# A change to a kernel

A Trainium2 kernel in raw Bass. Each change is traced through the code before it is run; then its result is given, and at the end why.

## The inputs

The reference program's inputs, by name, type and shape:

~~~text
x: float32 [8, 512, 256]
ctx_1024: float32 [8, 1024, 256]
mask_BxSxS2_bk0: bool [8, 512, 1024]
L0_xattn_w_q: float32 [256, 256]
L0_xattn_w_k: float32 [256, 256]
L0_xattn_w_v: float32 [256, 256]
L0_xattn_w_o: float32 [256, 256]
L0_ffn_w_router: float32 [256]
L0_ffn_W_qkv: float32 [768, 256]
L0_ffn_W_out: float32 [256, 256]
L0_ffn_g1: float32 [256]
L0_ffn_g2: float32 [256]
L0_ffn_W1: float32 [682, 256]
L0_ffn_W2: float32 [682, 256]
L0_ffn_W3: float32 [256, 682]
~~~

## The kernel

This version passes the check below. Parts that the changes do not touch are left out, as marked.

~~~python
from contextlib import ExitStack
import concourse.bass as bass
from concourse import mybir
P = 128
B = 8
S = 512
SK = 1024
D = 256
H = 16
HD = D // H
KC = D // P
QT = S // P
KT = SK // P
M2 = 2
H8 = H // M2
G = 4
HG = H // G
NPAIR = 6
K_PART = [0, 0, 0, 1, 1, 2]
Q_PART = [0, 1, 2, 0, 1, 0]
K_RUNS = [(0, 0, 3, 1), (1, 3, 2, 1), (2, 5, 1, 1)]
Q_RUNS = [(0, 0, 2, 3), (0, 5, 1, 1), (1, 1, 2, 3), (2, 2, 1, 1)]
N_RUNS = len(K_RUNS) + len(Q_RUNS)
ROW_MASK = NPAIR * HD
ROW_MAX = ROW_MASK + 1
ROWS = ROW_MAX + 3
CAP = 128
DFF = 682
FT = 6
BIG = 2.0 ** 30
SAFE = 60.0
LN_EPS = 1e-5
RMS_EPS = 1e-6
# ... lines 34 to 37 left out
ALU = mybir.AluOpType
ACT = mybir.ActivationFunctionType
AX = mybir.AxisListType
def take(eng, sem, n=1):
    eng.wait_ge(sem, n)
    eng.sem_inc(sem, -n)
def program(nc, io, out):
    dram = lambda name, shape, dt: nc.dram_tensor(name, shape, dt, kind="Internal").ap()
# ... lines 46 to 49 left out
    with ExitStack() as top:
        sb = lambda name, shape, dt=F32: top.enter_context(nc.sbuf_tensor(name, shape, dt))
        bank = [top.enter_context(nc.psum_tensor(f"bank{i}", [P, 512], F32)) for i in range(4, 8)]
        pair_bank = [top.enter_context(nc.psum_tensor(f"pair_bank{i}", [P, 2, 512], F32)) for i in range(2)]
# ... lines 54 to 61 left out
def project_phase(nc, top, io, ks_dram, qs_dram, v_dram, banks, ident, flags, flags_i, ones3):
    with ExitStack() as ctx:
        sb = lambda name, shape, dt=F32: ctx.enter_context(nc.sbuf_tensor(name, shape, dt))
        sem = lambda name: top.enter_context(nc.semaphore(name))
# ... lines 66 to 116 left out
        USE = {"k00": 0, "k01": 1, "k10": 2, "k11": 3, "v0": 4, "v1": 5, "v2": 6, "v3": 7,
# ... lines 118 to 121 left out
        def part(i, kind, m, half, j):
            return parts_q[i][m][:, j, :] if kind == "q" else parts_k[i][m][:, j, half * 512:(half + 1) * 512]
# ... lines 124 to 126 left out
            def weights(w, src, s):
                sp.dma_start(w[:], src.rearrange("(c p) n -> p c n", p=P)).then_inc(s, 16)
            def load(b, i):
                take(sp, ctx_free)
                sp.dma_start(ctx_sb[i][:], io["ctxT"][b].rearrange("(c p) k -> p c k", p=P)).then_inc(ctx_in[i], 16)
                take(sp, x_free)
                sp.dma_start(x_sb[i][:], io["x"][b].rearrange("(t p) d -> p t d", p=P)).then_inc(x_in[i], 16)
                take(sp, mask_free)
                sp.dma_start(mask_u8[i][:], io["mask"][b].rearrange("(t p) k -> p t k", p=P)).then_inc(mask_in[i], 16)
            def store_parts(b, i, m, parts, dst, runs):
                blocks = dst[b, m, 0:ROW_MASK].rearrange("(r d) h k -> (d h) r k", d=HD)
                for j, r0, n, step in runs:
                    src = parts[:, j, :].unsqueeze(1)
                    sp.dma_start(blocks[:, r0:r0 + (n - 1) * step + 1:step, :],
                                 src.broadcast_to([P, n, src.shape[2]])).then_inc(parts_stored[i], 16)
# ... lines 142 to 203 left out
                    def head_part(n):
                        kind, m, half = qk_tiles[n]
                        take(act, qk_ready)
                        nc.scalar.activation(part(i, kind, m, half, 0), tile_bank(kind, m, half), ACT.Copy
                                             ).then_inc(head_part_ready, 1)
                    def middle_part(n):
                        kind, m, half = qk_tiles[n]
                        take(act, rest_ready)
                        nc.scalar.activation(part(i, kind, m, half, 1), rest[n % 3][:], ACT.Copy).then_inc(mid_ready, 1)
                    def mask_sum(t):
                        nc.scalar.activation(mask_bf[:, t], mask_u8[i][:, t], ACT.Copy, accum_out=masked[:, t:t + 1])
# ... lines 215 to 227 left out
                    def v_tiles(n):
                        take(act, v_ready)
                        nc.scalar.activation(v_sb[:, 2 * n:2 * n + 2, :], banks[USE[f"v{n}"]], ACT.Copy
                                             ).then_inc(bank_free[USE[f"v{n}"]], 1)
# ... lines 232 to 273 left out
                    def rest_and_max(n):
                        kind, m, half = qk_tiles[n]
                        take(dve, head_part_ready)
                        take(dve, rest_used)
                        nc.vector.tensor_tensor(rest[n % 3][:], tile_bank(kind, m, half), part(i, kind, m, half, 0),
                                                ALU.subtract).then_inc(rest_ready, 1)
                        nc.vector.tensor_reduce(absmax[:, n:n + 1], tile_bank(kind, m, half), op=ALU.max, axis=AX.X,
                                                apply_absolute_value=True).then_inc(tile_free(kind, m, half), 1)
# ... lines 282 to 335 left out
            def use_bank(name):
                take(pe, bank_free[USE[name]])
                return banks[USE[name]]
            with pe.Fori(0, B // 2) as bb:
                for i in range(2):
                    def project(kind, m, half):
                        w, src = (wq, xnT) if kind == "q" else (wk, ctx_sb[i])
                        dst = use_bank(f"q{m}" if kind == "q" else f"k{m}{half}")
                        for kc in range(KC):
                            last = nc.tensor.matmul(dst, w[:, kc, m * P:(m + 1) * P],
                                                    src[:, kc, half * 512:(half + 1) * 512],
                                                    start=(kc == 0), stop=(kc == KC - 1))
                            if kind == "q" and m == 0 and kc == 0:
                                last.then_inc(maskbf_free, 1)
                        last.then_inc(qk_ready, 1)
# ... lines 351 to 391 left out
def maximum_phase(nc, top, io, ks_dram, qs_dram, mask_dram, pair_bank, bank, ident, flags_i):
    with ExitStack() as ctx:
        sb = lambda name, shape, dt=F32: ctx.enter_context(nc.sbuf_tensor(name, shape, dt))
        sem = lambda name: top.enter_context(nc.semaphore(name))
# ... lines 396 to 491 left out
def main_phase(nc, top, io, out, ks_dram, qs_dram, v_dram, mask_dram, pair_bank, bank, ident, flags_i, ones3):
    o_bank, misc = bank[0:2], bank[2:4]
    with ExitStack() as ctx:
        sb = lambda name, shape, dt=F32: ctx.enter_context(nc.sbuf_tensor(name, shape, dt))
        sem = lambda name: top.enter_context(nc.semaphore(name))
# ... lines 497 to 509 left out
        wout = sb("wout", [P, G, D])
        w1, w2 = (sb(n, [P, KC, FT * P]) for n in ("w1", "w2"))
        w3 = sb("w3", [P, FT, D])
        wr_b, g1_b, g2_b = (sb(n, [P, D]) for n in ("wr_b", "g1_b", "g2_b"))
        iota_r = sb("iota_r", [P, CAP])
        before = sb("before", [P, QT, S], BF16)
# ... lines 516 to 574 left out
        N_W = 1 + 1 + 4 + 1 + 1 + 2 + 3
        @block.sync
        def _(sp):
            general = sp.value_load(flags_i[0:1, 0:1], min_val=0, max_val=1)
            def load_group(b, g):
                m, h0 = g // (G // M2), (g % (G // M2)) * HG
                take(sp, group_free)
                sp.dma_start(ks[0:ROW_MAX, g], ks_dram[b, m, 0:ROW_MAX, h0:h0 + HG, :]).then_inc(group_in[g], 16)
                sp.dma_start(qs[0:ROWS, g], qs_dram[b, m, :, h0:h0 + HG, :]).then_inc(group_in[g], 16)
                take(sp, v_in_free)
                src = v_dram[b].rearrange("(t p) n -> p t n", p=P)[:, :, g * HG * HD:(g + 1) * HG * HD]
                sp.dma_start(v_in_sb[g % 2][:], src).then_inc(v_in[g % 2], 16)
            def compact(g):
                if g == 0:
                    take(sp, ot_free)
                take(sp, opad_ready)
                r0 = (g % 2) * HG * HD
                for j in range(HG):
                    sp.dma_start(o_t[r0 + HD * j:r0 + HD * (j + 1), g // 2], o_pad[32 * j:32 * j + HD, g]
                                 ).then_inc(ot_ready, 16)
            def load_mask(b):
                with sp.If(general == 1):
                    take(sp, maskfix_free)
                    sp.dma_start(mask_fix[:], mask_dram[b].rearrange("(t p) k -> p t k", p=P)).then_inc(maskfix_in, 16)
            def load_x(b):
                take(sp, xres_free)
                sp.dma_start(x1[:], io["x"][b].rearrange("(t p) d -> p t d", p=P)).then_inc(xres_in, 16)
            def store(b):
                take(sp, out_ready)
                sp.dma_start(out[b].rearrange("(t p) d -> p t d", p=P), out_sb[:]).then_inc(out_stored, 16)
# ... lines 605 to 612 left out
            for j in range(HG):
                sp.dma_start(wout[32 * j:32 * j + HD], wout_rows[j]).then_inc(w_in, 16)
            sp.dma_start(w1[:, :, 0:DFF], io["w1T"].rearrange("(c p) n -> p c n", p=P)).then_inc(w_in, 16)
            sp.dma_start(w2[:, :, 0:DFF], io["w2T"].rearrange("(c p) n -> p c n", p=P)).then_inc(w_in, 16)
            full = DFF // P
# ... lines 618 to 650 left out
        def _(pool):
            def spread_v(g):
                take(pool, v_in[g % 2], 16)
                take(pool, va_free)
                nc.gpsimd.tensor_copy(va[:, :, g, :, 0:HD], v_in_sb[g % 2][:].rearrange("p t (h d) -> p t h d", h=HG)
                                      ).then_inc(va_ready, 1)
                pool.drain().then_inc(v_in_free, 1)
            nc.gpsimd.memset(va[:].rearrange("p t g h c -> p (t g h) c")[:, :, HD:32], 1.0)
            nc.gpsimd.memset(v_s[:, :, HD:32], 1.0)
            nc.gpsimd.memset(wout[:], 0.0)
            nc.gpsimd.memset(w1[:, :, DFF:], 0.0)
            nc.gpsimd.memset(w2[:, :, DFF:], 0.0)
            nc.gpsimd.memset(w3[:, DFF // P], 0.0)
# ... lines 664 to 684 left out
            def rms(col):
                take(pool, ms_ready)
                nc.gpsimd.tensor_scalar(ms[:, col + 1:col + 2], ms[:, col:col + 1], 1.0 / D, RMS_EPS, ALU.mult, ALU.add)
                pool.drain()
                nc.gpsimd.tensor_tensor(ms[:, col:col + 1], ms[:, col + 1:col + 2], neg_half[:, 0:1], ALU.pow
                                        ).then_inc(rms_ready, 1)
            def norm():
                take(pool, var2_ready)
                nc.gpsimd.tensor_scalar(veps[:], mv[:, :, 1], LN_EPS, None, ALU.add)
                pool.drain()
                nc.gpsimd.tensor_tensor(rstd[:], veps[:], neg_half[:], ALU.pow).then_inc(rstd2_ready, 1)
            def make_base():
                take(pool, y_ready)
                take(pool, base_free)
                nc.gpsimd.tensor_tensor(base[:], x1[:], y[:], ALU.add).then_inc(base_ready, 1)
                pool.drain().then_inc(xres_free, 1)
            def batch(first, last):
                norm()
                spread_v(3)
                rms(0)
                if not first:
                    rms(2)
                if not last:
                    spread_v(0)
                    spread_v(1)
                make_base()
                if not last:
                    spread_v(2)
# ... lines 713 to 723 left out
        def act_step(act, s):
            for pr in range(2):
                take(act, s_ready[pr])
                nc.scalar.activation(probs[s % 2][:, 2 * pr:2 * pr + 2, :], pair_bank[pr][:], ACT.Exp,
                                     scale=HD ** -0.5).then_inc(s_read[pr], 1)
        def act_ffn(act, stage):
            if stage == "selT":
                take(act, selT_ready)
                nc.scalar.activation(sel_t[:], misc[1][:], ACT.Copy).then_inc(misc_free[1], 1)
                act.drain().then_inc(selT_sb, 1)
            elif stage == "spread":
                take(act, spread_ready)
                nc.scalar.activation(all_scores[:], misc[1][:], ACT.Copy).then_inc(misc_free[1], 1)
                act.drain().then_inc(all_ready, 1)
            elif stage == "hid2T":
                take(act, hid2T_ready)
                nc.scalar.activation(hid_t[:], misc[1][:, 0:KC * CAP].rearrange("p (c k) -> p c k", c=KC), ACT.Copy
                                     ).then_inc(misc_free[1], 1)
                act.drain().then_inc(hid2T_sb, 1)
            elif stage == "hidT":
                take(act, hidT_ready)
                nc.scalar.activation(hid_t[:], misc[1][:, 0:KC * CAP].rearrange("p (c k) -> p c k", c=KC), ACT.Copy
                                     ).then_inc(misc_free[1], 1)
                act.drain().then_inc(hidT_sb, 1)
            elif stage == "qv":
                take(act, qv_ready)
                nc.scalar.activation(q_t[:], misc[1][:, 0:KC * CAP].rearrange("p (c k) -> p c k", c=KC), ACT.Copy)
                nc.scalar.activation(v_s[:, :, 0:HD], misc[1][:, D:2 * D].rearrange("p (h d) -> p h d", h=H), ACT.Copy).then_inc(misc_free[1], 1)
                act.drain().then_inc(qv_sb, 1)
            elif stage == "exp":
                take(act, scm_ready)
                nc.scalar.activation(sc[:], sc[:], ACT.Exp, scale=HD ** -0.5).then_inc(p_ready, 1)
            elif stage.startswith("pT"):
# ... lines 757 to 760 left out
                if n == 3:
                    act.drain().then_inc(pT_sb, 1)
            elif stage in ("u0", "u1"):
                r = int(stage[1])
                take(act, u_ready)
                take(act, sig_used)
                nc.scalar.activation(sig[r][:], misc[0][:, 0:3 * P], ACT.Exp, scale=-1.0)
                nc.scalar.activation(up[r][:], misc[0][:, 0:3 * P], ACT.Copy).then_inc(misc_free[0], 1)
            elif stage in ("w0", "w1"):
                r = int(stage[1])
                take(act, w_ready)
# ... lines 772 to 775 left out
        def _(act):
            def batch(parts):
                for s in range(G * KT):
                    act_step(act, s)
                    for part, stage, at in ACT_SLOT:
                        if at == s and part in parts:
                            act_ffn(act, stage)
            batch("")
            batch("A")
            with act.Fori(2, B) as b:
                batch("AB")
            for stage in ACT_END:
                act_ffn(act, stage)
        def normalised(dve, dst, src, free):
            nc.vector.tensor_copy(o_sb[:], src[:]).then_inc(free, 1)
            dve.drain()
            nc.vector.transpose(den[:], o_sb[:])
            dve.drain()
            nc.vector.reciprocal(inv[:], den[:].rearrange("p (c r) -> p c r", r=32)[:, :, HD])
            dve.drain()
            nc.vector.tensor_copy(den[:].rearrange("p (c r) -> p c r", r=32), inv[:].unsqueeze(2).broadcast_to([P, S // 32, 32]))
            dve.drain()
            nc.vector.transpose(den_rows[:], den[:])
            dve.drain()
            return nc.vector.tensor_tensor(dst, o_sb[:], den_rows[:], ALU.mult)
        def group_end(dve, g):
            dve.drain()
            take(dve, o_ready)
            dve.sem_inc(group_free, 1)
            dve.sem_inc(va_free, 1)
            normalised(dve, o_pad[:, g], o_bank[g % 2], o_free).then_inc(opad_ready, 1)
        def square_sum(dve, src, col):
            nc.vector.scalar_tensor_tensor(out=prod, in0=src, scalar=1.0, in1=src, op0=ALU.mult, op1=ALU.mult,
                                           accum_out=ms[:, col:col + 1])
            dve.drain().then_inc(ms_ready, 1)
# ... lines 811 to 937 left out
            def batch(parts):
                for part, stage in DVE_ORDER:
                    if part == "group":
                        group_end(dve, stage)
                    elif part in parts:
                        dve_ffn(dve, stage)
            batch("")
            take(dve, consts)
            batch("A")
            with dve.Fori(2, B) as b:
                batch("AB")
            for stage in DVE_END:
                dve_ffn(dve, stage)
        def scores(pe, s, general, first):
            g, t = s // KT, s % KT
            if t == 0:
                take(pe, group_in[g], 32)
            if general and s == 0:
                if not first:
                    take(pe, s_read[0])
                    take(pe, s_read[1])
                    pe.sem_inc(maskfix_free, 1)
                take(pe, maskfix_in, 16)
            for pr in range(2):
                if s > 0 or (not first and not general):
                    take(pe, s_read[pr])
                for e in range(2):
                    j = 2 * pr + e
                    last = nc.tensor.matmul(pair_bank[pr][:, e], ks[0:ROWS, g, j, t * P:(t + 1) * P],
                                            qs[0:ROWS, g, j, :], start=True, stop=not general)
                    if general:
                        for n in range(QT):
                            last = nc.tensor.matmul(pair_bank[pr][:, e, n * P:(n + 1) * P],
                                                    mask_fix[:, n, t * P:(t + 1) * P], lower[:],
                                                    start=False, stop=(n == QT - 1))
                last.then_inc(s_ready[pr], 1)
        def values(pe, s):
            g, t = s // KT, s % KT
            if t == 0:
                take(pe, va_ready)
                take(pe, o_free)
            for j in range(HG):
                last = nc.tensor.matmul(o_bank[g % 2][32 * j:32 * j + 32], va[:, t, g, j], probs[s % 2][:, j],
                                        start=(t == 0), stop=(t == KT - 1))
            if t == KT - 1:
                last.then_inc(o_ready, 1)
        def pe_attention(pe, parts, general, first=False):
            for s in range(G * KT):
                scores(pe, s, general, first)
                if s > 0 or not first:
                    values(pe, (s - 1) % (G * KT))
                for part, stage, at in PE_SLOT:
                    if at == s and part in parts:
                        pe_ffn(pe, stage)
        def transposes(dst, srcs):
            for n, src in enumerate(srcs):
                last = nc.tensor.transpose(dst[:, n * P:(n + 1) * P], src, ident[:])
            return last
        def product(dst, pairs):
            for n, (a, c) in enumerate(pairs):
                last = nc.tensor.matmul(dst, a, c, start=(n == 0), stop=(n == len(pairs) - 1))
            return last
        def pe_ffn(pe, stage):
            if stage in ("wo0", "wo1", "wo2", "wo3"):
                t = int(stage[2])
                pr, e = t // 2, t % 2
                if t == 0:
                    take(pe, ot_ready, 16 * G * HG)
                if e == 0:
                    take(pe, misc_free[pr])
                last = product(misc[pr][:, e * D:(e + 1) * D], [(o_t[:, c, t * P:(t + 1) * P], wo[:, c]) for c in range(KC)])
                if e == 1:
                    last.then_inc(wo_ready, 1)
            elif stage == "spread":
                take(pe, score_ready)
                take(pe, misc_free[1])
                transposes(misc[1], [score[:, t:t + 1].broadcast_to([P, P]) for t in range(QT)]).then_inc(spread_ready, 1)
            elif stage == "gather":
                take(pe, sel_ready)
                take(pe, misc_free[1])
                product(misc[1][:, 0:D], [(sel[:, t], y[:, t]) for t in range(QT)]).then_inc(gather_ready, 1)
            elif stage == "selT":
                take(pe, misc_free[1])
                transposes(misc[1], [sel[:, t] for t in range(QT)]).then_inc(selT_ready, 1)
            elif stage == "hid2T":
                take(pe, hid2_ready)
                take(pe, misc_free[1])
                transposes(misc[1], [x_keep[:, c * P:(c + 1) * P] for c in range(KC)]).then_inc(hid2T_ready, 1)
            elif stage == "hidT":
                take(pe, hid_ready)
                take(pe, misc_free[1])
                transposes(misc[1], [hid[:, c * P:(c + 1) * P] for c in range(KC)]).then_inc(hidT_ready, 1)
            elif stage == "q":
                take(pe, hidT_sb)
                take(pe, misc_free[1])
                for n in range(2):
                    product(misc[1][:, n * CAP:(n + 1) * CAP],
                            [(wqkv[:, c, n * P:(n + 1) * P], hid_t[:, c]) for c in range(KC)])
            elif stage == "v":
                product(misc[1][:, D:2 * D], [(hid_t[:, c], wqkv[:, c, 2 * D:3 * D]) for c in range(KC)]
                        ).then_inc(qv_ready, 1)
            elif stage in ("k0", "k1"):
                n = int(stage[1])
                if n == 0:
                    take(pe, misc_free[0])
                last = product(misc[0][:, n * CAP:(n + 1) * CAP],
                               [(wqkv[:, c, D + n * P:D + (n + 1) * P], hid_t[:, c]) for c in range(KC)])
                if n == 1:
                    last.then_inc(k_ready, 1)
            elif stage in ("sc0", "sc1"):
                m = int(stage[2])
                if m == 0:
                    take(pe, kb_ready)
                    take(pe, qv_sb)
                for e in range(2):
                    take(pe, misc_free[e])
                    nc.tensor.matmul(misc[e][:], q_t[:, m], k_block[:, m, 4 * e:4 * e + 4, :], start=True, stop=True
                                     ).then_inc(sc_ready, 1)
            elif stage in ("pT0", "pT1"):
                m = int(stage[2])
                if m == 0:
                    take(pe, p_ready)
                for e in range(2):
                    take(pe, misc_free[e])
                    h0 = 8 * m + 4 * e
                    transposes(misc[e], [sc[:, h] for h in range(h0, h0 + 4)]).then_inc(pT_ready, 1)
            elif stage in ("pv0", "pv1"):
                r = int(stage[2])
                if r == 0:
                    take(pe, pT_sb)
                    take(pe, misc_free[0])
                for g in range(2 * r, 2 * r + 2):
                    for j in range(HG):
                        last = nc.tensor.matmul(misc[0][32 * j:32 * j + 32, g * CAP:(g + 1) * CAP], v_s[:, HG * g + j],
                                                p_t[:, HG * g + j], start=True, stop=True)
                if r == 1:
                    last.then_inc(pv_ready, 1)
            elif stage.startswith("wout"):
                g = int(stage[4])
                if g == 0:
                    take(pe, os_ready)
                    take(pe, misc_free[0])
                last = nc.tensor.matmul(misc[0][:, 0:D], os_t[:, g], wout[:, g], start=(g == 0), stop=(g == G - 1))
                if g == G - 1:
                    last.then_inc(att_ready, 1)
            elif stage in ("u0", "u1", "w0", "w1a", "w1b"):
                r = int(stage[1])
                if stage == "u0":
                    take(pe, hid2T_sb)
                w, i, ready = (w1, 0, u_ready) if stage[0] == "u" else (w2, 1, w_ready)
                tiles = {"w1a": (0, 1), "w1b": (2,)}.get(stage, (0, 1, 2))
                if 0 in tiles:
                    take(pe, misc_free[i])
                for f in tiles:
                    last = product(misc[i][:, f * P:(f + 1) * P],
                                   [(w[:, c, (3 * r + f) * P:(3 * r + f + 1) * P], hid_t[:, c]) for c in range(KC)])
                if 2 in tiles:
                    last.then_inc(ready, 1)
            elif stage in ("down0", "down1"):
                r = int(stage[4])
                take(pe, gate_ready)
                if r == 0:
                    take(pe, misc_free[0])
                for f in range(3 * r, 3 * r + 3):
                    last = nc.tensor.matmul(misc[0][:, 0:D], gate[:, f], w3[:, f], start=(f == 0), stop=(f == FT - 1))
                if r == 1:
                    last.then_inc(ff_ready, 1)
            elif stage in ("scat1", "scat0"):
                pr = int(stage[4])
                if pr == 1:
                    take(pe, delta_ready)
                    take(pe, selT_sb)
                take(pe, misc_free[pr])
                for e in range(2):
                    t = 2 * pr + e
                    last = nc.tensor.matmul(misc[pr][:, e * D:(e + 1) * D], sel_t[:, t * P:(t + 1) * P], att[:],
                                            start=True, stop=True)
                last.then_inc(scat_ready, 1)
        @block.tensor
        def _(pe):
            in_general = pe.value_load(flags_i[0:1, 0:1], min_val=0, max_val=1)
            pe.wait_ge(rows_set, 16)
            take(pe, lower_set)
            def batches(general):
                pe_attention(pe, "", general, first=True)
                pe.wait_ge(w_in, 16 * N_W)
                pe_attention(pe, "A", general)
                with pe.Fori(2, B) as b:
                    pe_attention(pe, "AB", general)
                take(pe, s_read[0])
                take(pe, s_read[1])
                values(pe, G * KT - 1)
            with pe.If(in_general == 1):
                batches(True)
            with pe.Else():
                batches(False)
            for stage in PE_END:
                pe_ffn(pe, stage)
PE_SLOT = [("B", "pv0", 1), ("B", "pv1", 1), ("B", "selT", 2), ("A", "wo0", 3), ("A", "wo1", 4), ("A", "wo2", 5),
           ("A", "wo3", 6), ("B", "wout0", 7), ("B", "wout1", 8), ("A", "spread", 9), ("B", "wout2", 10),
           ("B", "wout3", 11), ("A", "gather", 13), ("A", "hidT", 15), ("A", "q", 16), ("A", "v", 17), ("A", "k0", 18), ("A", "k1", 18),
           ("B", "hid2T", 18), ("B", "u0", 19), ("B", "w0", 20), ("B", "u1", 21), ("B", "w1a", 22), ("B", "w1b", 23),
           ("A", "sc0", 24), ("A", "sc1", 25), ("B", "down0", 26), ("B", "down1", 27),
           ("B", "scat1", 28), ("B", "scat0", 29), ("A", "pT0", 30), ("A", "pT1", 31)]
ACT_SLOT = [("B", "selT", 2), ("A", "spread", 9), ("A", "hidT", 15), ("A", "qv", 17),
            ("B", "hid2T", 18), ("B", "u0", 19), ("B", "w0", 20), ("B", "u1", 21), ("B", "w1", 23), ("A", "exp", 28),
            ("A", "pT0", 30), ("A", "pT1", 30), ("A", "pT2", 31), ("A", "pT3", 31)]
DVE_ORDER = [("B", "base"), ("B", "os"), ("A", "x1"), ("A", "y"), ("A", "rank"), ("A", "hid"), ("group", 0),
             ("B", "hid2"), ("A", "k_block"), ("group", 1), ("B", "gate0"), ("B", "gate1"), ("A", "softmax"),
             ("B", "delta"), ("group", 2), ("B", "out"), ("A", "keep"), ("group", 3)]
PE_END = ["pv0", "pv1", "selT", "wo0", "wo1", "wo2", "wo3", "wout0", "wout1", "spread", "wout2", "wout3", "gather",
          "hidT", "q", "v", "k0", "k1", "hid2T", "sc0", "sc1", "u0", "w0", "u1", "w1a", "w1b", "pT0", "pT1", "pv0", "pv1",
          "down0", "down1", "scat1", "scat0", "wout0", "wout1", "wout2", "wout3", "selT", "hid2T",
          "u0", "w0", "u1", "w1a", "w1b", "down0", "down1", "scat1", "scat0"]
ACT_END = ["selT", "spread", "hidT", "qv", "hid2T", "u0", "w0", "u1", "w1", "exp", "pT0", "pT1", "pT2", "pT3",
           "selT", "hid2T", "u0", "w0", "u1", "w1"]
DVE_END = ["base", "os", "x1", "y", "rank", "hid", "hid2", "k_block", "softmax", "gate0", "gate1", "keep", "os",
           "delta", "out", "hid2", "base", "gate0", "gate1", "delta", "out"]
def kernel(**inputs):
    import numpy as np
    import concourse.bacc as bacc
    from concourse import mybir
    from concourse.bass_utils import run_bass_kernel_spmd
    c = np.ascontiguousarray
    a = {k: np.asarray(v) for k, v in inputs.items()}
    def head_minor(w):
        return c(w.reshape(M2, H8, HD, D).transpose(0, 2, 1, 3).reshape(D, D).T)
    arrays = {
        "x": c(a["x"]),
        "ctxT": c(a["ctx_1024"].transpose(0, 2, 1)),
        "mask": c(a["mask_BxSxS2_bk0"]),
        "wqT": head_minor(a["L0_xattn_w_q"]),
        "wkT": head_minor(a["L0_xattn_w_k"]),
        "wvT": c(a["L0_xattn_w_v"].T),
        "woT": c(a["L0_xattn_w_o"].T),
        "w_router": c(a["L0_ffn_w_router"]),
        "wqkvT": c(a["L0_ffn_W_qkv"].T),
        "woutT": c(a["L0_ffn_W_out"].T),
        "g1": c(a["L0_ffn_g1"]),
        "g2": c(a["L0_ffn_g2"]),
        "w1T": c(a["L0_ffn_W1"].T),
        "w2T": c(a["L0_ffn_W2"].T),
        "w3T": c(a["L0_ffn_W3"].T),
    }
    nc = bacc.Bacc("TRN2", target_bir_lowering=False, num_devices=1)
    io = {n: nc.dram_tensor(f"in_{n}", v.shape, mybir.dt.from_np(v.dtype), kind="ExternalInput").ap()
          for n, v in arrays.items()}
    out = nc.dram_tensor("out_dram", (B, S, D), mybir.dt.float32, kind="ExternalOutput").ap()
    program(nc, io, out)
    r = run_bass_kernel_spmd(nc, [{f"in_{n}": v for n, v in arrays.items()}], core_ids=[0])
    return r.results[0]["out_dram"]
~~~

## The check

Each version is built for the chip and then run in the instruction-level simulator with its race detector on. The run must end, and the outputs must be finite and agree with the reference within bounds. A version can fail by a data race, a semaphore race, a deadlock, NaN or inf, wrong values, a read of memory that it has not written, or a refusal by the build. The simulator fills memory that was never written with NaN and refuses most reads of bytes that still belong to an earlier tile.

## Change 1, to the kernel above

~~~diff
--- before.py
+++ after.py
@@ -1136,12 +1136,12 @@
 PE_SLOT = [("B", "pv0", 1), ("B", "pv1", 1), ("B", "selT", 2), ("A", "wo0", 3), ("A", "wo1", 4), ("A", "wo2", 5),
            ("A", "wo3", 6), ("B", "wout0", 7), ("B", "wout1", 8), ("A", "spread", 9), ("B", "wout2", 10),
            ("B", "wout3", 11), ("A", "gather", 13), ("A", "hidT", 15), ("A", "q", 16), ("A", "v", 17), ("A", "k0", 18), ("A", "k1", 18),
-           ("B", "hid2T", 18), ("B", "u0", 19), ("B", "w0", 20), ("B", "u1", 21), ("B", "w1a", 22), ("B", "w1b", 23),
+           ("B", "hid2T", 18), ("B", "u0", 19), ("B", "w0", 20), ("B", "u1", 21), ("B", "w1a", 22), ("B", "w1b", 22),
            ("A", "sc0", 24), ("A", "sc1", 25), ("B", "down0", 26), ("B", "down1", 27),
            ("B", "scat1", 28), ("B", "scat0", 29), ("A", "pT0", 30), ("A", "pT1", 31)]
-ACT_SLOT = [("B", "selT", 2), ("A", "spread", 9), ("A", "hidT", 15), ("A", "qv", 17),
-            ("B", "hid2T", 18), ("B", "u0", 19), ("B", "w0", 20), ("B", "u1", 21), ("B", "w1", 23), ("A", "exp", 28),
-            ("A", "pT0", 30), ("A", "pT1", 30), ("A", "pT2", 31), ("A", "pT3", 31)]
+ACT_SLOT = [("B", "pT3", 0), ("B", "selT", 2), ("A", "spread", 9), ("A", "hidT", 15), ("A", "qv", 17),
+            ("B", "hid2T", 18), ("B", "u0", 19), ("B", "w0", 20), ("B", "u1", 21), ("B", "w1", 22), ("A", "exp", 28),
+            ("A", "pT0", 30), ("A", "pT1", 30), ("A", "pT2", 31)]
 DVE_ORDER = [("B", "base"), ("B", "os"), ("A", "x1"), ("A", "y"), ("A", "rank"), ("A", "hid"), ("group", 0),
              ("B", "hid2"), ("A", "k_block"), ("group", 1), ("B", "gate0"), ("B", "gate1"), ("A", "softmax"),
              ("B", "delta"), ("group", 2), ("B", "out"), ("A", "keep"), ("group", 3)]
@@ -1149,7 +1149,7 @@
           "hidT", "q", "v", "k0", "k1", "hid2T", "sc0", "sc1", "u0", "w0", "u1", "w1a", "w1b", "pT0", "pT1", "pv0", "pv1",
           "down0", "down1", "scat1", "scat0", "wout0", "wout1", "wout2", "wout3", "selT", "hid2T",
           "u0", "w0", "u1", "w1a", "w1b", "down0", "down1", "scat1", "scat0"]
-ACT_END = ["selT", "spread", "hidT", "qv", "hid2T", "u0", "w0", "u1", "w1", "exp", "pT0", "pT1", "pT2", "pT3",
+ACT_END = ["pT3", "selT", "spread", "hidT", "qv", "hid2T", "u0", "w0", "u1", "w1", "exp", "pT0", "pT1", "pT2", "pT3",
            "selT", "hid2T", "u0", "w0", "u1", "w1"]
 DVE_END = ["base", "os", "x1", "y", "rank", "hid", "hid2", "k_block", "softmax", "gate0", "gate1", "keep", "os",
            "delta", "out", "hid2", "base", "gate0", "gate1", "delta", "out"]
~~~

### Trace

1. Hunks in order.
   - PE_SLOT: "w1b" (part B) goes from step 23 to 22. It writes misc[1] columns 256:384 and increments w_ready.
   - ACT_SLOT: "pT3" leaves ("A", 31) and becomes ("B", 0), the first entry. It touches pT_ready, misc[1], p_t, pT_sb and, in left-out lines, presumably misc_free. "w1" goes from 23 to 22.
   - ACT_END: "pT3" is put in front. The later pT0 to pT3 stay.

2. pT3 count. Does each batch of transposes still get four evacuations? ACT runs `batch("")`, `batch("A")`, six trips of `batch("AB")`, then ACT_END. `batch("A")` does pT0, pT1, pT2. Trip 1 (b=2) does the owed pT3 at s=0 and its own pT0 to pT2. A middle trip repeats this, and b=7 leaves one owed. ACT_END's leading "pT3" pays it, and the second group in ACT_END serves PE_END's own pT0, pT1. PE issues pT0, pT1 seven times in the batches and once at the end, which is 8 × 4 = 32 pT_ready increments. ACT takes 7 × 3 + 6 + 1 + 4 = 32. Equal, and `batch("")` takes none because its `parts` is empty.

3. Can the delayed pT3 hang PE? At step 31 PE pT1 e=0 takes misc_free[0] and e=1 takes misc_free[1]. ACT pT0 and pT1 at s=30 evacuate those banks. PE then goes to scores(0) of the next batch, whose `take(pe, s_read[pr])` needs act_step(31), which stands before pT2 on ACT. In the general branch the same two s_read takes and a maskfix wait apply, and neither needs pT3. ACT does act_step(0), then pT3, whose pT_ready was issued by PE at step 31.
   PE step 1: scores(1) needs the s_read increments of act_step(0); values(0) follows; then pv0 does `take(pe, pT_sb)`. The signal comes from `act.drain().then_inc(pT_sb, 1)` at s=0, after pT3. ACT needs nothing from PE step 1 to get there, so no cycle arises.

4. Is misc[1] overwritten while pT3 still waits to read it? After pT1 on PE, the next stages are pv0 and pv1, which write misc[0] only and take misc_free[0]. The next misc[1] writer is selT at step 2: `take(pe, misc_free[1])`. Only one credit per bank circulates. The credit for pT1's second tile can come only from its evacuator, pT3; the exact line is among those left out. ACT then does selT at s=2, after pT3 in its queue. In PE_END the sequence is pv0, pv1, selT, and ACT_END is pT3, selT: the same order.

5. Are p_t bytes safe? pv0 and pv1 read `p_t[:, HG * g + j]` after the pT_sb take, and the drain before that signal follows all four ACT writes. The previous batch's pv reads precede pT0 of this batch on PE's in-order matmul stream, and ACT's writes wait on pT_ready. act_step(0) now comes before pT3, writing probs[0], a different buffer. Its old reader, values(30), was issued in step 31 before scores(0), and the Trainium skill states that matmuls complete in program order, so s_ready covers it.

6. w1b at step 22. PE_SLOT keeps w1a before w1b, so at step 22 PE runs scores(22), values(21), w1a, w1b. w1a has `if 0 in tiles: take(pe, misc_free[i])`; w1b takes nothing and uses the next columns of the bank already held. w_ready rises after w1b through `if 2 in tiles`. The weights and hid_t are those w1a reads, with hid2T_sb taken at u0.

7. ACT w1 at s=22. It stands after act_step(22) and before act_step(23). Would ACT block there with PE waiting? PE's way to w1b needs scores(22), for which s_read of act_step(21) suffices, and misc_free[1] after w0. If ACT's w0 frees that bank, it ran at s=20. If DVE's gate0 does, gate0 comes after group 1, whose o_ready is values(15) at step 16, and after k_block, fed by k1 at step 18. hid2 is fed by wout3 at step 11. None needs step 23. PE scores(23) needs only act_step(22)'s s_read, issued before w1. Had w1 moved to 22 with w1b left at 23, scores(23) would still pass, so even that order shows no cycle.
   Lines 772 to 775 are left out; w1's other waits, if any, would be on gate work ahead of group 2 in DVE_ORDER, and group 2 is the first to need step 24.

8. DVE at the tail. gate1 is reached after gate0, with its w1 data now slightly earlier; down0 at 26 still takes gate_ready. The end lists for PE and DVE are untouched, and ACT_END keeps u and w order. No operand, shape or allocation changes, so the build has nothing new to refuse.

9. Weighing. Counts balance, and each moved stage keeps its producer before it and its consumer after. The riskiest access is pT3's read of misc[1] across the batch boundary; it is closed by selT's `take(pe, misc_free[1])` and pv0's `take(pe, pT_sb)`. Forecast: the version passes; residual doubt lies in the left-out pT and w lines.

Verdict before the run: it passes the check (chance of passing: 94 in 100).

### Result

The version passed the check.

## Why change 1 passed

A near version deadlocked:

~~~text
DeadlockException: Deadlock detected!
simulate(): machine quiescent with 5 timeline(s) still parked — deadlock:
  Core 0: PE waits for ACT, ACT waits for PE.
  The program has branches, so an instruction said to be still to come may never run.
  Core 0: PE is stuck at I-8512 (EventSemaphore, just before kernel.py:1071): pT_sb (Sem223) is 0 and must be >= 1. ACT I-3199 (Drain, just before kernel.py:732) would add 1, but comes 40 instructions after I-3144, where ACT is stuck.
[cut]
~~~

From that version to this one:

~~~diff
--- before.py
+++ after.py
@@ -1137,9 +1137,9 @@
            ("A", "wo3", 6), ("B", "wout0", 7), ("B", "wout1", 8), ("A", "spread", 9), ("B", "wout2", 10),
            ("B", "wout3", 11), ("A", "gather", 13), ("A", "hidT", 15), ("A", "q", 16), ("A", "v", 17), ("A", "k0", 18), ("A", "k1", 18),
-           ("B", "hid2T", 18), ("B", "u0", 19), ("B", "w0", 20), ("B", "u1", 21), ("B", "w1a", 22), ("B", "w1b", 23),
+           ("B", "hid2T", 18), ("B", "u0", 19), ("B", "w0", 20), ("B", "u1", 21), ("B", "w1a", 22), ("B", "w1b", 22),
            ("A", "sc0", 24), ("A", "sc1", 25), ("B", "down0", 26), ("B", "down1", 27),
            ("B", "scat1", 28), ("B", "scat0", 29), ("A", "pT0", 30), ("A", "pT1", 31)]
 ACT_SLOT = [("B", "pT3", 0), ("B", "selT", 2), ("A", "spread", 9), ("A", "hidT", 15), ("A", "qv", 17),
-            ("B", "hid2T", 18), ("B", "u0", 19), ("B", "w0", 20), ("B", "u1", 21), ("B", "w1", 23), ("A", "exp", 28),
+            ("B", "hid2T", 18), ("B", "u0", 19), ("B", "w0", 20), ("B", "u1", 21), ("B", "w1", 22), ("A", "exp", 28),
             ("A", "pT0", 30), ("A", "pT1", 30), ("A", "pT2", 31)]
 DVE_ORDER = [("B", "base"), ("B", "os"), ("A", "x1"), ("A", "y"), ("A", "rank"), ("A", "hid"), ("group", 0),
@@ -1150,5 +1150,5 @@
           "down0", "down1", "scat1", "scat0", "wout0", "wout1", "wout2", "wout3", "selT", "hid2T",
           "u0", "w0", "u1", "w1a", "w1b", "down0", "down1", "scat1", "scat0"]
-ACT_END = ["selT", "spread", "hidT", "qv", "hid2T", "u0", "w0", "u1", "w1", "exp", "pT0", "pT1", "pT2", "pT3",
+ACT_END = ["pT3", "selT", "spread", "hidT", "qv", "hid2T", "u0", "w0", "u1", "w1", "exp", "pT0", "pT1", "pT2", "pT3",
            "selT", "hid2T", "u0", "w0", "u1", "w1"]
 DVE_END = ["base", "os", "x1", "y", "rank", "hid", "hid2", "k_block", "softmax", "gate0", "gate1", "keep", "os",
~~~

The rule comes from the code: each "pT3" tagged B answers the fourth `pT_ready` increment of the previous batch. The last batch of the `act.Fori(2, B)` loop has no successor, so the tail must pay its "pT3" before PE's first tail "pv0".

PE raises `pT_ready` 7 × 4 times in the batches and 4 times in PE_END, 32 in all. ACT runs pT stages 7 × 3 times, then 6 in the loop, then 1 + 4 in ACT_END, also 32. `act.drain().then_inc(pT_sb, 1)` runs 6 + 1 + 1 = 8 times, against 6 + 2 executions of "pv0".

The leading "pT3" in ACT_END keeps this right. The near version lacked it. Its ACT_END began with "selT", while PE_END began with "pv0", whose `take(pe, pT_sb)` found 0. The message says PE needs the Drain I-3199, 40 instructions after I-3144, where ACT is stuck. ACT's wait is likely `take(act, selT_ready)`, which PE's "selT" would meet only after "pv0" and "pv1".

Inside the loop the "pT3" at s=0, whose takes are among the left-out lines, presumably needs only `pT_ready`, raised at step 31 of the previous batch, and PE's "pv0" follows at step 1. Moving "w1b" and ACT's "w1" to 22 does not bear on that fault: "w1a" still comes first and holds misc[1].

On a chip. No chip run of this version is shown, and a pass in the simulator leaves that open.

The trace in hindsight. The forecast was right. Step 2 decided it: "b=7 leaves one owed. ACT_END's leading "pT3" pays it", which is the line the near version lacked. Recounted, 32 against 32 stands. Step 3 closes the loop case.

Step 7 has one false claim: "group 2 is the first to need step 24". DVE_ORDER has "softmax" and "delta" before group 2; "sc0" raises sc_ready at 24 and "down1" raises ff_ready at 27, and those two stages likely take them in the left-out dve_ffn. The claim was not needed.

Step 4's single credit per bank and pT3's release of misc[1] rested on left-out lines. The pass settles for the simulator that selT's write is ordered after pT3's read. The order with "w1" at 22 and "w1b" at 23 is not run.

To carry over. When a stage of a software-pipelined loop is moved into the next trip, count its signals over prologue, loop and tail, and check that the tail pays the owed stage before the other engine's first wait on it.
